# A change to a kernel

A Trainium2 kernel in raw Bass. Each change is traced through the code before it is run; then its result is given, and at the end why.

## The inputs

From the reference program:

~~~python
kernel_name = 'mk_conv_seq_d2_conv_nchw64_4b49e2'
~~~

The reference program's inputs, by name, type and shape:

~~~text
x: float32 [8, 64, 128, 128]
L0_conv_Wq: float32 [64, 64]
L0_conv_bq: float32 [64]
L0_conv_Wk: float32 [64, 64]
L0_conv_bk: float32 [64]
L0_conv_dw0: float32 [64, 1, 5, 1]
L0_conv_bdw0: float32 [64]
L0_conv_pw0: float32 [64, 64]
L0_conv_bpw0: float32 [64]
L0_conv_g0: float32 [64]
L0_conv_be0: float32 [64]
L0_conv_dw1: float32 [64, 1, 1, 5]
L0_conv_bdw1: float32 [64]
L0_conv_pw1: float32 [64, 64]
L0_conv_bpw1: float32 [64]
L0_conv_g1: float32 [64]
L0_conv_be1: float32 [64]
L0_conv_Wh: float32 [64, 128]
L0_conv_bh: float32 [64]
L0_conv_Wo: float32 [64, 64]
L0_conv_bo: float32 [64]
L0_conv_Wp: float32 [64, 64]
L0_conv_bp: float32 [64]
L0_conv_gn: float32 [64]
L0_conv_bn_: float32 [64]
L1_conv_in_proj_w: float32 [256, 64]
L1_conv_conv_w: float32 [128, 4]
L1_conv_conv_b: float32 [128]
L1_conv_x_proj_w: float32 [36, 128]
L1_conv_dt_proj_w: float32 [128, 4]
L1_conv_dt_proj_b: float32 [128]
L1_conv_A_log: float32 [128, 16]
L1_conv_D: float32 [128]
L1_conv_out_proj_w: float32 [64, 128]
L1_conv_proj_w: float32 [64, 64]
L1_conv_proj_b: float32 [64]
L1_conv_ln_g: float32 [64]
L1_conv_ln_b: float32 [64]
~~~

## The kernel

This version passes the check below. Parts that the changes do not touch are left out, as marked.

~~~python
from contextlib import ExitStack
import numpy as np
import concourse.bass as bass
from concourse import mybir
F32 = mybir.dt.float32
BF16 = mybir.dt.bfloat16
ALU = mybir.AluOpType
ACT = mybir.ActivationFunctionType
AX = mybir.AxisListType
LN_EXP = "natural_log_exp_and_others"
P = 128
B, C, H, W = 8, 64, 128, 128
HP, WP = H // 2, W // 2
N = HP * WP
TB = 512
NQ = N // TB
KT = N // P
MAX_ROW_T = 20
PADH = HP + 4
D = 128
S = 16
TAPS = 4
EPS = 1e-5
INV_STD = float(1.0 / np.sqrt(1.0 + 1e-5))
TILES = B * H * W // TB
TPI = TILES // B
PAIRS = TPI // 2
HEAD = 64
TAIL = 576
LAYOUT = [
# ... lines 31 to 44 left out
NCOL = _o
def operand(tile, name):
    o, r, c = AT[name]
    return tile[0:r, o:o + c]
def attention_phase(nc, x, small, sel, zn):
    with ExitStack() as ctx:
        def sb(name, shape, dt=F32):
            return ctx.enter_context(nc.sbuf_tensor(name, shape, dt))
        def psum(name):
            return ctx.enter_context(nc.psum_tensor(name, [P, TB], F32))
        def sem(name):
            return ctx.enter_context(nc.semaphore(name))
# ... lines 57 to 61 left out
        xb = sb("xb", [P, PADH * WP])
        xv = xb[0:64, :].rearrange("p (h w) -> p h w", w=WP)
        xh = xb[64:128, :].rearrange("p (h w) -> p h w", w=WP + 4)
        yc = sb("yc", [P, N])
        yg = sb("yg", [P, N])
        tg = sb("tg", [P, N])
        kf = sb("kf", [P, N])
        qf = sb("qf", [P, N])
        ka = sb("ka", [P, N], BF16)
        qh = sb("qh", [P, N], BF16)
        qm = sb("qm", [P, N], BF16)
        v = sb("v", [P, KT, C + 1])
        sg = sb("sg", [P, TB])
        kb = sb("kb", [P, TB])
        prob = [sb(f"prob{i}", [P, TB]) for i in range(3)]
        mpart = sb("mpart", [P, 32])
        mq = sb("mq", [P, 4])
        osb = sb("osb", [P, TB])
# ... lines 80 to 88 left out
        gsum = sb("gsum", [P, 1])
        gapf = sb("gapf", [P, 1])
        dwq = sb("dwq", [P, 5])
        woq = sb("woq", [64, 64])
# ... lines 93 to 95 left out
        wc = sb("wc", [P, P])
        bqq = sb("bqq", [P, 2])
        st = [psum(f"st{i}") for i in range(2)]
        s1 = [psum(f"s1{i}") for i in range(2)]
# ... lines 100 to 102 left out
        vb = psum("vb")
        zt = zb[:, 0:4 * (C + 1)].rearrange("p (q c) -> p q c", c=C + 1)
# ... lines 105 to 110 left out
        x_in = [sem(f"x_in{i}") for i in range(2)]
        rows_added = sem("rows_added")
        pooled = [sem(f"pooled{i}") for i in range(2)]
        conv_step = sem("conv_step")
        conv_done = sem("conv_done")
        setup_v = sem("setup_v")
        setup_p = sem("setup_p")
        setup_a = sem("setup_a")
        gap_v = sem("gap_v")
        tg_ready = sem("tg_ready")
        q_mm = sem("q_mm")
        k_mm = sem("k_mm")
        sig_done = sem("sig_done")
        kb_done = sem("kb_done")
        kf_done = sem("kf_done")
        kh_done = sem("kh_done")
        ka_done = sem("ka_done")
        v_mm = sem("v_mm")
        v_done = sem("v_done")
        gelu_done = sem("gelu_done")
        ph_mm = sem("ph_mm")
        qf_done = sem("qf_done")
        qh_done = sem("qh_done")
        qm_done = sem("qm_done")
        krow = sem("krow")
# ... lines 136 to 143 left out
        o_done = sem("o_done")
        zt_mm = sem("zt_mm")
        z_step = sem("z_step")
        var_done = sem("var_done")
        ln_step = sem("ln_step")
# ... lines 149 to 153 left out
        def _(sp):
            sp.dma_start(wt[:, :], small).then_inc(small_in, 16)
            sp.wait_ge(zeroed, 3)
            sp.dma_start(zn[0:HEAD, :], zeros[0:HEAD, :]).then_inc(pads_out, 16)
            for i in range(TAIL // 64):
                o = HEAD + B * N + 64 * i
                sp.dma_start(zn[o:o + 64, :], zeros[0:64, :]).then_inc(pads_out, 16)
            def load_x(b, first):
                with sp.Fori(0, 4) as c2:
                    for s in range(2):
                        sp.wait_ge(pooled[s], (b * 4 + c2) * 2)
                        for h in range(2):
                            sp.dma_start(xin[s][64 * h:64 * h + 64, :, :].rearrange("p h w -> p (h w)"),
                                         x[b, :, bass.ds((c2 * 2 + s) * 2048, 2048)]).then_inc(x_in[s], 16)
            def store_zn(b):
                with sp.Fori(0, NQ // 2) as j2:
                    for s in range(2):
                        sp.wait_ge(zn_ready[s], b * (NQ // 2) + j2 + 1)
                        dst = zn[bass.ds(HEAD + b * N + (j2 * 2 + s) * TB, TB), :]
                        sp.dma_start(dst.rearrange("(q p) c -> p q c", p=P),
                                     znb[s][:, :, :]).then_inc(zn_out[s], 16)
            load_x(0, True)
            with sp.Fori(0, B - 1) as b:
                load_x(b + 1, False)
                store_zn(b)
            store_zn(B - 1)
            for s in range(2):
                sp.wait_ge(zn_out[s], 16 * B * NQ // 2)
            sp.wait_ge(pads_out, 16 * (1 + TAIL // 64))
        @block.gpsimd
        def _(pool):
            pool.memset(zeros[:, :], 0.0).then_inc(zeroed, 1)
            pool.memset(xb[:, :], 0.0).then_inc(zeroed, 1)
            pool.memset(v[:, :, C:C + 1], 1.0).then_inc(zeroed, 1)
            pool.wait_ge(zeroed, 3)
            with pool.Fori(0, B) as b:
                pool.wait_ge(v_mm, b * 4)
                pool.wait_ge(tg_ready, b * 2)
                pool.wait_ge(conv_done, b * 2)
                pool.sem_inc(pool_passed, 1)
                with pool.Fori(0, 4) as c2:
                    for s in range(2):
                        c = c2 * 2 + s
                        pool.wait_ge(x_in[s], (b * 4 + c2 + 1) * 32)
                        pool.wait_ge(pooled[1 - s], (b * 4 + c2 + s) * 2)
                        pool.tensor_tensor(rowsum[:, :, :], xin[s][:, 0:16:2, :], xin[s][:, 1:16:2, :],
                                           ALU.add).then_inc(rows_added, 1)
                        pool.wait_ge(rows_added, (b * 4 + c2) * 2 + s + 1)
                        pool.tensor_tensor(xv[:, bass.ds(2 + c * 8, 8), :], rowsum[0:64, :, 0:W:2],
                                           rowsum[0:64, :, 1:W:2], ALU.add).then_inc(pooled[s], 1)
                        pool.tensor_tensor(xh[:, bass.ds(c * 8, 8), 2:2 + WP], rowsum[64:128, :, 0:W:2],
                                           rowsum[64:128, :, 1:W:2], ALU.add).then_inc(pooled[s], 1)
        @block.vector
        def _(dve):
            dve.wait_ge(small_in, 16)
            dve.tensor_scalar(dwq[:, :], w("dw"), 0.25, None, ALU.mult).then_inc(setup_v, 1)
            dve.tensor_scalar(woq[:, :], w("woT"), 0.25, None, ALU.mult).then_inc(setup_v, 1)
            for i in range(2):
                dve.tensor_scalar(sbr[:, i:i + 1], w(f"g{i}"), INV_STD, None, ALU.mult).then_inc(setup_v, 1)
            dve.wait_ge(setup_v, 4)
            for i in range(2):
                dve.tensor_scalar(pws[:, i, :], w(f"pw{i}"), sbr[:, i:i + 1], None, ALU.mult).then_inc(setup_v, 1)
            for i in range(2):
                dve.scalar_tensor_tensor(tbr[:, i, 0:1], w(f"bpw{i}"), sbr[:, i:i + 1], w(f"be{i}"),
                                         ALU.mult, ALU.add).then_inc(setup_v, 1)
            dve.wait_ge(setup_p, 2)
            dve.tensor_scalar(wc[:, :], st[0][:, 0:P], C ** -0.5, None, ALU.mult).then_inc(setup_v, 1)
            dve.tensor_scalar(bqq[:, 0:1], st[1][:, 0:1], w("bh"), C ** -0.5, ALU.add, ALU.mult).then_inc(setup_v, 1)
            def convolutions(b):
                yv = yc[0:64, :].rearrange("p (h w) -> p h w", w=WP)
                yh = yc[64:128, :].rearrange("p (h w) -> p h w", w=WP)
                for k in range(5):
                    iv = xv[:, k:k + HP, :]
                    ih = xh[:, :, k:k + WP]
                    if k == 0:
                        dve.wait_ge(gelu_done, b * NQ)
                        dve.tensor_scalar(yv, iv, dwq[0:64, k:k + 1], None, ALU.mult).then_inc(conv_step, 1)
                        dve.tensor_scalar(yh, ih, dwq[64:128, k:k + 1], None, ALU.mult).then_inc(conv_step, 1)
                    else:
                        done = conv_done if k == 4 else conv_step
                        dve.wait_ge(conv_step, b * 8 + 2 * k)
                        dve.scalar_tensor_tensor(yv, iv, dwq[0:64, k:k + 1], yv, ALU.mult,
                                                 ALU.add).then_inc(done, 1)
                        dve.scalar_tensor_tensor(yh, ih, dwq[64:128, k:k + 1], yh, ALU.mult,
                                                 ALU.add).then_inc(done, 1)
            def maxima(g):
                for t in range(32):
                    dve.wait_ge(s1_mm, g * 32 + t + 1)
                    dve.tensor_reduce(mpart[:, t:t + 1], s1[t % 2][:, :], AX.X, ALU.max).then_inc(s1_max, 1)
                    if t % 8 == 7:
                        qb = t // 8
                        dve.wait_ge(s1_max, g * 32 + t + 1)
                        if t == 7:
                            dve.wait_ge(mrow_mm, g)
                        dve.tensor_reduce(mq[:, qb:qb + 1], mpart[:, t - 7:t + 1], AX.X,
                                          ALU.max).then_inc(mq_done, 1)
            def normalise(b, j2, s):
                g = b * NQ + j2 * 2 + s
                dve.wait_ge(zt_mm, g + 1)
                dve.reciprocal(rden[:, :], zt[:, :, C]).then_inc(z_step, 1)
                dve.wait_ge(z_step, g * 9 + 1)
                for qb in range(4):
                    vq = v[:, bass.ds((j2 * 2 + s) * 4 + qb, 1), 0:C].rearrange("p a c -> p (a c)")
                    dve.scalar_tensor_tensor(z[:, qb, :], zt[:, qb, 0:C], rden[:, qb:qb + 1], vq,
                                             ALU.mult, ALU.add).then_inc(z_step, 1)
                for qb in range(4):
                    dve.wait_ge(z_step, g * 9 + 2 + qb)
                    dve.bn_stats(stats[:, qb, :], z[:, qb, :]).then_inc(z_step, 1)
                dve.wait_ge(z_step, g * 9 + 9)
                dve.sem_inc(dve_passed, 1)
                for qb in range(4):
                    dve.bn_aggr(mv[:, qb, :], stats[:, qb, :]).then_inc(var_done, 1)
                dve.wait_ge(rstd_done, g + 1)
                dve.wait_ge(var_done, g * 4 + 4)
                for qb in range(4):
                    dve.tensor_scalar(zn1[:, qb, :], z[:, qb, :], mv[:, qb, 0:1], rstd[:, qb:qb + 1],
                                      ALU.subtract, ALU.mult).then_inc(ln_step, 1)
                dve.wait_ge(ln_step, g * 5 + 4)
                dve.tensor_tensor(zn2[:, :, :], zn1[:, :, :], w("gn").unsqueeze(1).broadcast_to([P, 4, C]),
                                  ALU.mult).then_inc(ln_step, 1)
                dve.wait_ge(ln_step, g * 5 + 5)
                dve.wait_ge(zn_out[s], (b * (NQ // 2) + j2) * 16)
                dve.tensor_tensor(znb[s][:, :, :], zn2[:, :, :], w("bn").unsqueeze(1).broadcast_to([P, 4, C]),
                                  ALU.add).then_inc(zn_ready[s], 1)
            with dve.Fori(0, B) as b:
                for s in range(2):
                    dve.wait_ge(pooled[s], (b + 1) * 8)
                dve.tensor_reduce(gsum[0:64, :], xv[:, 2:2 + HP, :], AX.XY, ALU.add).then_inc(gap_v, 1)
                dve.tensor_reduce(gsum[64:128, :], xh[:, :, 2:2 + WP], AX.XY, ALU.add).then_inc(gap_v, 1)
                dve.wait_ge(gap_v, b * 3 + 2)
                dve.tensor_scalar(gapf[:, :], gsum[:, :], 1.0 / (16 * N), None, ALU.mult).then_inc(gap_v, 1)
                convolutions(b)
                with dve.Fori(0, NQ) as ch:
                    g = b * NQ + ch
                    cols = bass.ds(ch * TB, TB)
                    dve.wait_ge(sig_done, g + 1)
                    dve.wait_ge(k_mm, g + 1)
                    dve.scalar_tensor_tensor(kb[:, :], st[1][:, :], w("bk"), sg[:, :], ALU.add,
                                             ALU.mult).then_inc(kb_done, 1)
                    dve.wait_ge(kb_done, g + 1)
                    dve.tensor_tensor(kf[:, cols], kb[:, :], tg[:, cols], ALU.add).then_inc(kf_done, 1)
                    dve.wait_ge(kh_done, g + 1)
                    dve.tensor_tensor(ka[64:128, cols], kf[64:128, cols], ka[64:128, cols],
                                      ALU.subtract).then_inc(ka_done, 1)
                dve.wait_ge(ka_done, (b + 1) * NQ)
                dve.memset(kf[64:65, :], 1.0).then_inc(krow, 1)
                with dve.Fori(0, 4) as c:
                    dve.wait_ge(v_mm, b * 4 + c + 1)
                    dve.tensor_tensor(v[:, bass.ds(c * 8, 8), 0:C], vb[:, :].rearrange("p (t c) -> p t c", c=C),
                                      w("bo").unsqueeze(1).broadcast_to([P, 8, C]), ALU.add).then_inc(v_done, 1)
                with dve.Fori(0, NQ) as ch:
                    g = b * NQ + ch
                    cols = bass.ds(ch * TB, TB)
                    dve.wait_ge(qh_done, g + 1)
                    dve.tensor_tensor(qm[:, cols], qf[:, cols], qh[:, cols], ALU.subtract).then_inc(qm_done, 1)
                maxima(b * NQ)
                with dve.Fori(0, NQ // 2 - 1) as j2:
                    for s in range(2):
                        maxima(b * NQ + j2 * 2 + s + 1)
                        normalise(b, j2, s)
                maxima(b * NQ + NQ - 1)
                normalise(b, NQ // 2 - 1, 0)
                normalise(b, NQ // 2 - 1, 1)
        @block.scalar
        def _(act):
            def exps(g, next_cols):
                for t in range(KT):
                    if t == MAX_ROW_T and next_cols is not None:
                        max_row(g + 1, next_cols)
                    act.wait_ge(st_mm, g * KT + t + 1)
                    if t >= 3:
                        act.wait_ge(pv_mm, g * KT + t - 2)
                    act.activation(prob[t % 3][:, :], st[t % 2][:, :], ACT.Exp).then_inc(exp_done, 1)
            def max_row(g, cols):
                act.wait_ge(mrow_mm, g + 1)
                act.mul(qf[64:65, cols], rb[0:1, :], -1.0).then_inc(mrow_done, 1)
            def outputs(g):
                act.wait_ge(pv_mm, (g + 1) * KT)
                act.copy(osb[0:C + 1, :], ob[0:C + 1, :]).then_inc(o_done, 1)
            def rstds(g):
                act.wait_ge(var_done, g * 4 + 4)
                act.activation(lnv[:, :], mv[:, :, 1], ACT.Ln, bias=w("eps")).then_inc(setup_a, 1)
                act.wait_ge(setup_a, g + 1)
                act.activation(rstd[:, :], lnv[:, :], ACT.Exp, scale=-0.5).then_inc(rstd_done, 1)
            act.wait_ge(small_in, 16)
            with act.Fori(0, B) as b:
                act.wait_ge(gap_v, b * 3 + 3)
                tv = tg[0:64, :].rearrange("p (h w) -> p h w", w=WP)
                th = tg[64:128, :].rearrange("p (h w) -> p h w", w=WP)
                act.wait_ge(kf_done, b * NQ)
                act.activation(tv, xv[:, 2:2 + HP, :], ACT.Copy, scale=gapf[0:64, :]).then_inc(tg_ready, 1)
                act.activation(th, xh[:, :, 2:2 + WP], ACT.Copy, scale=gapf[64:128, :]).then_inc(tg_ready, 1)
                with act.Fori(0, NQ) as ch:
                    g = b * NQ + ch
                    cols = bass.ds(ch * TB, TB)
                    act.wait_ge(q_mm, g + 1)
                    act.wait_ge(kb_done, g)
                    act.activation(sg[:, :], st[0][:, :], ACT.Sigmoid, bias=w("bq")).then_inc(sig_done, 1)
                    act.wait_ge(kf_done, g + 1)
                    act.copy(ka[:, cols], kf[:, cols]).then_inc(kh_done, 1)
                act.wait_ge(conv_done, b * 2 + 2)
                act.wait_ge(ph_mm, b * NQ)
                with act.Fori(0, NQ) as ch:
                    cols = bass.ds(ch * TB, TB)
                    act.activation(yg[:, cols], yc[:, cols], ACT.Gelu, bias=w("bdw")).then_inc(gelu_done, 1)
                act.wait_ge(setup_v, 10)
                with act.Fori(0, NQ) as ch:
                    g = b * NQ + ch
                    cols = bass.ds(ch * TB, TB)
                    act.wait_ge(ph_mm, g + 1)
                    act.activation(qf[:, cols], s1[0][:, :], ACT.Identity, bias=bqq[:, 0:1]).then_inc(qf_done, 1)
                    act.wait_ge(qf_done, g + 1)
                    act.copy(qh[:, cols], qf[:, cols]).then_inc(qh_done, 1)
                act.preload_act_table_set(LN_EXP)
                act.wait_ge(qm_done, (b + 1) * NQ)
                max_row(b * NQ, slice(0, TB))
                with act.Fori(0, NQ - 1) as j:
                    g = b * NQ + j
                    exps(g, bass.ds((j + 1) * TB, TB))
                    outputs(g)
                    rstds(g)
                g = b * NQ + NQ - 1
                exps(g, None)
                outputs(g)
                rstds(g)
        @block.tensor
        def _(pe):
            pe.wait_ge(small_in, 16)
            pe.wait_ge(setup_v, 8)
            for i in range(2):
                mm = pe.matmul(st[0][64 * i:64 * i + 64, 0:P], pws[:, i, :], w(f"whT{i}"), start=True, stop=True)
            mm.then_inc(setup_p, 1)
            for i in range(2):
                mm = pe.matmul(st[1][:, 0:1], w(f"whT{i}"), tbr[:, i, 0:1], start=(i == 0), stop=(i == 1))
            mm.then_inc(setup_p, 1)
            pe.wait_ge(setup_v, 10)
            def score_block(t, j):
                qb, kc = t // 8, t % 8
                q = bass.ds(j * TB + qb * P, P)
                keys = ka[:, kc * TB:kc * TB + TB]
                pe.matmul(s1[t % 2][:, :], qh[:, q], keys, start=True, stop=False)
                pe.matmul(s1[t % 2][:, :], qm[:, q], keys, start=False, stop=True).then_inc(s1_mm, 1)
            def maxima_blocks(g, j, t):
                pe.wait_ge(s1_max, g * 32 + t - 1) if t >= 2 else pe.wait_ge(s1_max, g * 32)
                score_block(t, j)
            def max_rows(g):
                pe.wait_ge(mq_done, g * 4 + 4)
                pe.wait_ge(mrow_done, g)
                for qb in range(4):
                    mm = pe.matmul(rb[0:1, qb * P:qb * P + P], mq[:, qb:qb + 1], w("ident"),
                                   start=True, stop=True)
                mm.then_inc(mrow_mm, 1)
            def chunk(g, j, ahead):
                pe.wait_ge(mrow_done, g + 1)
                q = qf[0:C + 1, bass.ds(j * TB, TB)]
                for t in range(KT + 2):
                    if t < KT:
                        if t >= 2:
                            pe.wait_ge(exp_done, g * KT + t - 1)
                        pe.matmul(st[t % 2][:, :], kf[0:C + 1, t * P:t * P + P], q,
                                  start=True, stop=True).then_inc(st_mm, 1)
                    if ahead and t < KT // 2:
                        for u in (2 * t, 2 * t + 1):
                            maxima_blocks(g + 1, j + 1, u)
                    if ahead and t == MAX_ROW_T - 2:
                        max_rows(g + 1)
                    if t >= 2:
                        k = t - 2
                        if k == 0:
                            pe.wait_ge(o_done, g)
                        pe.wait_ge(exp_done, g * KT + k + 1)
                        pe.matmul(ob[0:C + 1, :], v[:, k, :], prob[k % 3][:, :], start=(k == 0),
                                  stop=(k == KT - 1)).then_inc(pv_mm, 1)
                pe.wait_ge(o_done, g + 1)
                pe.wait_ge(ln_step, g * 5)
                for qb in range(4):
                    mm = pe.matmul(zt[:, qb, :], osb[0:C + 1, qb * P:qb * P + P], w("wpX"), start=True, stop=True)
                mm.then_inc(zt_mm, 1)
            with pe.Fori(0, B) as b:
                pe.wait_ge(tg_ready, b * 2 + 2)
                pe.sem_inc(pe_passed, 1)
                with pe.Fori(0, NQ) as ch:
                    g = b * NQ + ch
                    cols = bass.ds(ch * TB, TB)
                    pe.wait_ge(sig_done, g)
                    pe.sem_inc(pe_passed, 1)
                    pe.matmul(st[0][:, :], w("wqT"), tg[0:64, cols], start=True, stop=True).then_inc(q_mm, 1)
                    pe.wait_ge(kb_done, g)
                    pe.sem_inc(pe_passed, 1)
                    pe.matmul(st[1][:, :], w("wkT"), tg[0:64, cols], start=True, stop=True).then_inc(k_mm, 1)
                pe.wait_ge(zt_mm, b * NQ)
                for c in range(4):
                    pe.wait_ge(v_done, b * 4 + c)
                    for t in range(8):
                        kt = c * 8 + t
                        mm = pe.matmul(vb[:, t * C:t * C + C], xb[0:64, 2 * WP + kt * P:2 * WP + kt * P + P],
                                       woq[:, :], start=True, stop=True)
                    mm.then_inc(v_mm, 1)
                with pe.Fori(0, NQ) as ch:
                    g = b * NQ + ch
                    pe.wait_ge(gelu_done, g + 1)
                    pe.wait_ge(qf_done, g)
                    pe.matmul(s1[0][:, :], wc[:, :], yg[:, bass.ds(ch * TB, TB)], start=True,
                              stop=True).then_inc(ph_mm, 1)
                pe.wait_ge(qm_done, (b + 1) * NQ)
                pe.wait_ge(krow, b + 1)
                pe.wait_ge(v_done, b * 4 + 4)
                for t in range(32):
                    maxima_blocks(b * NQ, 0, t)
                max_rows(b * NQ)
                with pe.Fori(0, NQ - 1) as j:
                    chunk(b * NQ + j, j, True)
                chunk(b * NQ + NQ - 1, NQ - 1, False)
K = 14
LEAD = 4
LAG = 2
def mamba_phase(nc, zn, small, sel, out):
    with ExitStack() as ctx:
        def sb(name, shape, dt=F32):
            return ctx.enter_context(nc.sbuf_tensor(name, shape, dt))
        def psum(name):
            return ctx.enter_context(nc.psum_tensor(name, [P, TB], F32))
        def sem(name):
            return ctx.enter_context(nc.semaphore(name))
# ... lines 478 to 497 left out
        rest = sb("rest", [96, TB])
# ... lines 499 to 540 left out
        v_mm = sem("m_v_mm")
# ... lines 542 to 576 left out
        def _(sp):
            sp.dma_start(wt[:, :], small).then_inc(small_in, 16)
            sp.dma_start(selb[:, :, :].rearrange("p n m -> p (n m)"), sel).then_inc(small_in, 16)
            def load(tau, par):
                for k in range(3):
                    sp.dma_start(zw[par][:, k, :], zn[bass.ds(HEAD + tau * P + 64 * (k - 1), P), :])\
                      .then_inc(zw_in[par], 16)
            sp.sem_inc(out_dma[1], 16)
            load(0, 0)
            load(1, 1)
            for tau in (2, 3):
                sp.wait_ge(zr_done, 2 * tau - 2)
                load(tau, tau % 2)
            with sp.Fori(0, B) as b:
                with sp.Fori(0, PAIRS) as i:
                    for s in range(2):
                        g = b * TPI + i * 2 + s
                        sp.wait_ge(zr_done, g * 2 + 6)
                        load(g + 4, s)
                        sp.wait_ge(add_done, g + 2)
                        sp.dma_start(out[b, :, bass.ds((i * 2 + s) * TB, TB)], ot[s][:, :])\
                          .then_inc(out_dma[s], 16)
            for s in range(2):
                sp.wait_ge(out_dma[s], 16 * (TILES // 2 + s))
            for s in range(2):
                sp.wait_ge(zw_in[s], 48 * (TILES // 2 + 2))
        @block.gpsimd
        def _(pool):
            def prep(n, tau, par, first):
                if n == 9:
                    pool.wait_ge(tv_done, tau + 1)
                    pool.wait_ge(dl_done, tau)
                    pool.tensor_tensor(cv[:, :], ev[:, :], tv[:, :], ALU.subtract).then_inc(cv_done, 1)
                    pool.wait_ge(cv_done, tau + 1)
                    pool.wait_ge(lv_done, tau + 1)
                    pool.tensor_tensor(l2[:, :], lv[:, :], cv[:, :], ALU.add).then_inc(l2_done, 1)
            def post(n, g, s, k):
                if n == 7:
                    residual(g, 1 - s, k)
            def residual(g, par, k):
                pool.wait_ge(so_done, g + 1)
                pool.wait_ge(ures_done, g)
                pool.wait_ge(out_dma[par], k * 16)
                pool.tensor_tensor(ot[par][:, :], so[:, :], ures[par][:, :], ALU.add).then_inc(add_done, 1)
            def step(n, g, first):
                c = g * S + n
                pool.wait_ge(scan_done, c + 1)
                pool.wait_ge(cc_done, c + 1)
                if not first or n >= 4:
                    pool.wait_ge(sum_mm, c - 3)
                pool.tensor_tensor(pr[:, n % 4, :], h[:, n, :], cc[:, n % 8, :], ALU.mult).then_inc(prod_done, 1)
            for n in range(K):
                prep(n, 0, 0, True)
            for n in range(K):
                step(n, 0, True)
                prep(n, 1, 1, True)
            with pool.Fori(0, B) as b:
                with pool.Fori(0, PAIRS) as i:
                    for s in range(2):
                        g = b * TPI + i * 2 + s
                        for n in range(K, S):
                            step(n, g, False)
                        for n in range(K):
                            step(n, g + 1, False)
                            post(n, g, s, b * PAIRS + i)
                            prep(n, g + 2, s, False)
            residual(TILES, 1, TILES // 2)
        @block.vector
        def _(dve):
# ... lines 646 to 648 left out
            dve.wait_ge(small_in, 32)
            dve.tensor_tensor(tapw[:, 0, :], w("inT")[:, 0:P], w("tapA"), ALU.mult).then_inc(ini_v, 1)
            dve.tensor_tensor(tapw[:, 1, :], w("inT")[:, 0:P], w("tapB"), ALU.mult).then_inc(ini_v, 1)
            dve.wait_ge(ini_a, 1)
            dve.tensor_scalar(a[:, :], aexp[:, :], -1.0, None, ALU.mult).then_inc(ini_v, 1)
            dve.wait_ge(ini_p, 3)
            dve.tensor_copy(wdl[:, :], bbank[0][:, 0:P]).then_inc(ini_v, 1)
# ... lines 656 to 659 left out
            def row_weights(tau, par, k, m):
                dve.wait_ge(zw_in[par], (k + 1) * 48)
                dve.wait_ge(u_mm, tau)
                for r in range(2):
                    dve.tensor_tensor(zr[:, 2 * r:2 * r + 2, :, :],
                                      zw[par][:, r:r + 2, :].unsqueeze(2).broadcast_to([P, 2, 2, C]),
                                      rowW[:, m, 2 * r:2 * r + 2].unsqueeze(2).unsqueeze(3)
                                      .broadcast_to([P, 2, 2, C]), ALU.mult).then_inc(zr_done, 1)
            def prep(n, tau, par, k, m, first):
                if n == 1:
# ... lines 670 to 679 left out
                if n == 8:
# ... lines 681 to 684 left out
                    dve.wait_ge(cv_done, tau)
                    dve.tensor_scalar(tv[:, :], ev[:, :], 1.0, -1.0, ALU.add, ALU.add).then_inc(tv_done, 1)
                if n == 10:
                    dve.wait_ge(mid_done, tau + 1)
                    dve.tensor_tensor(bcs[par][32:64, :], rest[32:64, :], bcs[par][32:64, :], ALU.subtract)\
                       .then_inc(bcs_done, 1)
                if n == 11:
                    dve.wait_ge(rv_done, tau + 1)
                    dve.wait_ge(l2_done, tau + 1)
                    if not first:
                        dve.wait_ge(da_done, (tau - 1) * S)
                    dve.tensor_tensor(dl[par][:, :], l2[:, :], rv[:, :], ALU.add).then_inc(dl_done, 1)
                    dve.wait_ge(dl_done, tau + 1)
                    dve.wait_ge(xc_done, tau + 1)
                    dve.tensor_tensor(du[par][:, :], dl[par][:, :], xc[par][:, :], ALU.mult).then_inc(du_done, 1)
                if n == 13:
                    row_weights(tau + 1, 1 - par, k + par, m + 1)
            def post(n, g, s):
# ... lines 703 to 706 left out
                if n == 2:
                    dve.wait_ge(sum_mm, (g + 1) * S)
                    dve.scalar_tensor_tensor(ya[:, :], xc[s][:, :], w("Dv"), ybank[:, :], ALU.mult,
                                             ALU.add).then_inc(ya_done, 1)
                    dve.wait_ge(ya_done, g + 1)
                    dve.wait_ge(pc_mm, g)
                    dve.tensor_tensor(yb[:, :], ya[:, :], sz[s][:, :], ALU.mult).then_inc(yb_done, 1)
                if n == 12:
                    dve.wait_ge(rs_done, g + 1)
                    dve.wait_ge(so_done, g + 1)
                    dve.scalar_tensor_tensor(qn[:, :], pbank[0:64, :], pbc[:, :], rs[:, :], ALU.add,
                                             ALU.mult).then_inc(qn_done, 1)
            def inputs(n, g, par, first):
                if not first or n >= 4:
                    dve.wait_ge(scan_done, g * S + n - 3)
                dve.wait_ge(bb_mm, g * S + n + 1)
                if n == 0:
                    dve.wait_ge(du_done, g + 1)
                dve.tensor_tensor(db[:, n % 4, :], bbank[n % 2][:, :], du[par][:, :], ALU.mult)\
                   .then_inc(db_done, 1)
            def step(n, g, par, first, fresh):
# ... lines 728 to 736 left out
                dve.tensor_tensor_scan(h[:, n, :], da[:, n % 8, :], db[:, n % 4, :], h[:, n, TB - 1:TB],
                                       ALU.mult, ALU.add).then_inc(scan_done, 1)
            row_weights(0, 0, 0, 0)
            for n in range(K):
# ... lines 741 to 756 left out
        def _(act):
# ... lines 758 to 761 left out
            def prep(n, tau, par, first):
                if n == 2:
# ... lines 764 to 766 left out
                    if not first:
                        act.wait_ge(hist_done, tau * 2)
                    act.copy(u2[par][0:64, 2:2 + TB], ubank[0:64, :]).then_inc(u2_done, 1)
                    act.copy(u2[par][64:128, 3:3 + TB], ubank[64:128, :]).then_inc(u2_done, 1)
                if n == 4:
                    act.wait_ge(conv_mm, tau + 1)
                    if not first:
                        act.wait_ge(ya_done, tau - 1)
                    act.activation(xc[par][:, :], vbank[:, :], ACT.Silu, bias=w("convb")).then_inc(xc_done, 1)
                    act.wait_ge(z_mm, tau + 1)
                    if not first:
# ... lines 778 to 782 left out
                if n == 7:
                    act.wait_ge(v_mm, tau + 1)
                    act.activation(av[:, :], vbank[:, :], ACT.Abs, bias=w("dtb")).then_inc(abs_done, 1)
                    act.wait_ge(bc_mm, tau + 1)
# ... lines 787 to 799 left out
            def finish(g):
                act.wait_ge(qn_done, g)
                act.wait_ge(add_done, g)
                act.activation(so[:, :], qn[:, :], ACT.Silu, bias=w("lnb"), scale=w("lng")).then_inc(so_done, 1)
# ... lines 804 to 815 left out
            def decay(n, g, par, first):
                c = g * S + n
                if n == 0:
                    act.wait_ge(dl_done, g + 1)
                if not first or n >= 8:
                    act.wait_ge(scan_done, c - 7)
                act.activation(da[:, n % 8, :], dl[par][:, :], ACT.Exp, scale=a[:, n:n + 1]).then_inc(da_done, 1)
            def copy_c(n, g, first):
                c = g * S + n
                act.wait_ge(cc_mm, c + 1)
                if not first or n >= 8:
                    act.wait_ge(prod_done, c - 7)
                act.copy(cc[:, n % 8, :], cbank[n % 2][:, :]).then_inc(cc_done, 1)
            def step(n, g, par, first):
                if n + LEAD < S:
                    copy_c(n + LEAD, g, first)
                    decay(n + LEAD, g, par, first)
                else:
                    copy_c(n + LEAD - S, g + 1, False)
                    decay(n + LEAD - S, g + 1, 1 - par, False)
# ... lines 836 to 895 left out
            def spread_b(n, g, par, first):
                if not first or n >= 2:
                    pe.wait_ge(db_done, g * S + n - 1)
                pe.matmul(bbank[n % 2][:, :], selb[:, n, :], bcs[par][:, :], start=True, stop=True)\
                  .then_inc(bb_mm, 1)
            def spread_c(n, g, par, first):
                if n == 0:
                    pe.wait_ge(bcs_done, g + 1)
                    pe.wait_ge(mid_done, g + 1)
                if not first or n >= 2:
                    pe.wait_ge(cc_done, g * S + n - 1)
                pe.matmul(cbank[n % 2][:, :], selb[:, S + n, :], bcs[par][:, :], start=True, stop=True)\
                  .then_inc(cc_mm, 1)
            def add_state(n, g):
                pe.wait_ge(prod_done, g * S + n + 1)
                if n == 0:
                    pe.wait_ge(ya_done, g)
                pe.matmul(ybank[:, :], w("ident"), pr[:, n % 4, :], start=(n == 0), stop=(n == S - 1))\
                  .then_inc(sum_mm, 1)
# ... lines 915 to 946 left out
def program(nc, x, small, sel, out):
    zn = nc.dram_tensor("zn_tokens", (HEAD + B * N + TAIL, C), F32, kind="Internal").ap()
    attention_phase(nc, x, small, sel, zn)
    mamba_phase(nc, zn, small, sel, out)
# ... lines 951 to 977 left out
def kernel(**inputs):
# ... lines 979 to 992 left out
    tap = l1("conv_w")
# ... lines 994 to 1016 left out
    args = [nc.dram_tensor(n, v.shape, mybir.dt.from_np(v.dtype), kind="ExternalInput").ap()
            for n, v in arrays.items()]
    out = nc.dram_tensor("out", (B, C, H * W), F32, kind="ExternalOutput").ap()
# ... lines 1020 to 1023 left out
~~~

## The check

Each version is built for the chip and then run in the instruction-level simulator with its race detector on. The run must end, and the outputs must be finite and agree with the reference within bounds. A version can fail by a data race, a semaphore race, a deadlock, NaN or inf, wrong values, a read of memory that it has not written, or a refusal by the build. The simulator fills memory that was never written with NaN and refuses most reads of bytes that still belong to an earlier tile. The race detector takes semaphore waits and drains, with what follows from them, as order. Queue order serves between TensorE's matmuls and transposes, except in the row-tile case below; on another engine it does not order a compute instruction's write after an earlier compute instruction's read, whatever the distance. It also counts as data races, when nothing orders them, two engines on one PSUM bank and 32-partition quadrant, reads included; two matmuls from different row tiles of one tiling mode into one bank and quadrant; and two Pool instructions in which different Q7 cores both read or both write the same 16 partitions, the cores being counted from each operand's start partition. A wait on an engine's compute instruction covers its earlier compute instructions. Most reads of SBUF or PSUM bytes last written under another tensor's name are refused, padding included.

## Change 1, to the kernel above

~~~diff
--- before.py
+++ after.py
@@ -71,7 +71,7 @@
         qh = sb("qh", [P, N], BF16)
         qm = sb("qm", [P, N], BF16)
         v = sb("v", [P, KT, C + 1])
-        sg = sb("sg", [P, TB])
+        sg = [sb(f"sg{i}", [P, TB]) for i in range(2)]
         kb = sb("kb", [P, TB])
         prob = [sb(f"prob{i}", [P, TB]) for i in range(3)]
         mpart = sb("mpart", [P, 32])
@@ -111,8 +111,9 @@
         x_in = [sem(f"x_in{i}") for i in range(2)]
         rows_added = sem("rows_added")
         pooled = [sem(f"pooled{i}") for i in range(2)]
-        conv_step = sem("conv_step")
-        conv_done = sem("conv_done")
+        tap_v = sem("tap_v")
+        tap_x = sem("tap_x")
+        tap_h = sem("tap_h")
         setup_v = sem("setup_v")
         setup_p = sem("setup_p")
         setup_a = sem("setup_a")
@@ -121,7 +122,7 @@
         q_mm = sem("q_mm")
         k_mm = sem("k_mm")
         sig_done = sem("sig_done")
-        kb_done = sem("kb_done")
+        kb_done = [sem(f"kb_done{i}") for i in range(2)]
         kf_done = sem("kf_done")
         kh_done = sem("kh_done")
         ka_done = sem("ka_done")
@@ -129,7 +130,7 @@
         v_done = sem("v_done")
         gelu_done = sem("gelu_done")
         ph_mm = sem("ph_mm")
-        qf_done = sem("qf_done")
+        qf_done = [sem(f"qf_done{i}") for i in range(2)]
         qh_done = sem("qh_done")
         qm_done = sem("qm_done")
         krow = sem("krow")
@@ -187,9 +188,10 @@
             pool.memset(v[:, :, C:C + 1], 1.0).then_inc(zeroed, 1)
             pool.wait_ge(zeroed, 3)
             with pool.Fori(0, B) as b:
-                pool.wait_ge(v_mm, b * 4)
+                pool.wait_ge(tap_h, b * 5)
+                pool.wait_ge(v_mm, b * NQ)
                 pool.wait_ge(tg_ready, b * 2)
-                pool.wait_ge(conv_done, b * 2)
+                pool.wait_ge(tap_v, b * NQ * 5)
                 pool.sem_inc(pool_passed, 1)
                 with pool.Fori(0, 4) as c2:
                     for s in range(2):
@@ -203,6 +205,21 @@
                                            rowsum[0:64, :, 1:W:2], ALU.add).then_inc(pooled[s], 1)
                         pool.tensor_tensor(xh[:, bass.ds(c * 8, 8), 2:2 + WP], rowsum[64:128, :, 0:W:2],
                                            rowsum[64:128, :, 1:W:2], ALU.add).then_inc(pooled[s], 1)
+                yh = yc[64:128, :].rearrange("p (h w) -> p h w", w=WP)
+                pool.wait_ge(pooled[0], (b + 1) * 8)
+                pool.wait_ge(pooled[1], (b + 1) * 8)
+                pool.wait_ge(gelu_done, b * NQ)
+                pool.wait_ge(ph_mm, b * NQ)
+                pool.wait_ge(setup_v, 4)
+                for k in range(5):
+                    tap = dwq[64:128, k:k + 1].unsqueeze(2).broadcast_to([64, HP, WP])
+                    to = yh if k == 0 else yg[64:128, :].rearrange("p (h w) -> p h w", w=WP)
+                    if k >= 2:
+                        pool.wait_ge(tap_h, b * 5 + k)
+                    pool.tensor_tensor(to, xh[:, :, k:k + WP], tap, ALU.mult).then_inc(tap_h if k == 0 else tap_x, 1)
+                    if k > 0:
+                        pool.wait_ge(tap_x, b * 4 + k)
+                        pool.tensor_tensor(yh, yh, to, ALU.add).then_inc(tap_h, 1)
         @block.vector
         def _(dve):
             dve.wait_ge(small_in, 16)
@@ -219,23 +236,17 @@
             dve.wait_ge(setup_p, 2)
             dve.tensor_scalar(wc[:, :], st[0][:, 0:P], C ** -0.5, None, ALU.mult).then_inc(setup_v, 1)
             dve.tensor_scalar(bqq[:, 0:1], st[1][:, 0:1], w("bh"), C ** -0.5, ALU.add, ALU.mult).then_inc(setup_v, 1)
-            def convolutions(b):
-                yv = yc[0:64, :].rearrange("p (h w) -> p h w", w=WP)
-                yh = yc[64:128, :].rearrange("p (h w) -> p h w", w=WP)
+            def vertical(b, ch):
+                yv = yc[0:64, bass.ds(ch * TB, TB)].rearrange("p (h w) -> p h w", w=WP)
                 for k in range(5):
-                    iv = xv[:, k:k + HP, :]
-                    ih = xh[:, :, k:k + WP]
+                    rows = xv[:, bass.ds(ch * 8 + k, 8), :]
                     if k == 0:
                         dve.wait_ge(gelu_done, b * NQ)
-                        dve.tensor_scalar(yv, iv, dwq[0:64, k:k + 1], None, ALU.mult).then_inc(conv_step, 1)
-                        dve.tensor_scalar(yh, ih, dwq[64:128, k:k + 1], None, ALU.mult).then_inc(conv_step, 1)
+                        dve.tensor_scalar(yv, rows, dwq[0:64, 0:1], None, ALU.mult).then_inc(tap_v, 1)
                     else:
-                        done = conv_done if k == 4 else conv_step
-                        dve.wait_ge(conv_step, b * 8 + 2 * k)
-                        dve.scalar_tensor_tensor(yv, iv, dwq[0:64, k:k + 1], yv, ALU.mult,
-                                                 ALU.add).then_inc(done, 1)
-                        dve.scalar_tensor_tensor(yh, ih, dwq[64:128, k:k + 1], yh, ALU.mult,
-                                                 ALU.add).then_inc(done, 1)
+                        dve.wait_ge(tap_v, (b * NQ + ch) * 5 + k)
+                        dve.scalar_tensor_tensor(yv, rows, dwq[0:64, k:k + 1], yv, ALU.mult,
+                                                 ALU.add).then_inc(tap_v, 1)
             def maxima(g):
                 for t in range(32):
                     dve.wait_ge(s1_mm, g * 32 + t + 1)
@@ -279,47 +290,52 @@
                 for s in range(2):
                     dve.wait_ge(pooled[s], (b + 1) * 8)
                 dve.tensor_reduce(gsum[0:64, :], xv[:, 2:2 + HP, :], AX.XY, ALU.add).then_inc(gap_v, 1)
-                dve.tensor_reduce(gsum[64:128, :], xh[:, :, 2:2 + WP], AX.XY, ALU.add).then_inc(gap_v, 1)
-                dve.wait_ge(gap_v, b * 3 + 2)
-                dve.tensor_scalar(gapf[:, :], gsum[:, :], 1.0 / (16 * N), None, ALU.mult).then_inc(gap_v, 1)
-                convolutions(b)
-                with dve.Fori(0, NQ) as ch:
-                    g = b * NQ + ch
-                    cols = bass.ds(ch * TB, TB)
-                    dve.wait_ge(sig_done, g + 1)
-                    dve.wait_ge(k_mm, g + 1)
-                    dve.scalar_tensor_tensor(kb[:, :], st[1][:, :], w("bk"), sg[:, :], ALU.add,
-                                             ALU.mult).then_inc(kb_done, 1)
-                    dve.wait_ge(kb_done, g + 1)
-                    dve.tensor_tensor(kf[:, cols], kb[:, :], tg[:, cols], ALU.add).then_inc(kf_done, 1)
-                    dve.wait_ge(kh_done, g + 1)
-                    dve.tensor_tensor(ka[64:128, cols], kf[64:128, cols], ka[64:128, cols],
-                                      ALU.subtract).then_inc(ka_done, 1)
+                dve.wait_ge(gap_v, b * 3 + 1)
+                for half in range(2):
+                    dve.tensor_scalar(gapf[64 * half:64 * half + 64, :], gsum[0:64, :], 1.0 / (16 * N), None,
+                                      ALU.mult).then_inc(gap_v, 1)
+                with dve.Fori(0, NQ // 2) as c2:
+                    for s in range(2):
+                        ch = c2 * 2 + s
+                        g = b * NQ + ch
+                        cols = bass.ds(ch * TB, TB)
+                        vertical(b, ch)
+                        dve.wait_ge(sig_done, g + 1)
+                        dve.wait_ge(k_mm, g + 1)
+                        dve.scalar_tensor_tensor(kb[:, :], s1[s][:, :], w("bk"), sg[s][:, :], ALU.add,
+                                                 ALU.mult).then_inc(kb_done[s], 1)
+                        dve.wait_ge(kb_done[s], b * (NQ // 2) + c2 + 1)
+                        dve.tensor_tensor(kf[:, cols], kb[:, :], tg[:, cols], ALU.add).then_inc(kf_done, 1)
+                        dve.wait_ge(v_mm, g + 1)
+                        dve.tensor_tensor(v[:, bass.ds(ch * 4, 4), 0:C],
+                                          vb[:, 0:4 * C].rearrange("p (t c) -> p t c", c=C),
+                                          w("bo").unsqueeze(1).broadcast_to([P, 4, C]), ALU.add).then_inc(v_done, 1)
+                        dve.wait_ge(kh_done, g + 1)
+                        dve.tensor_tensor(ka[64:128, cols], kf[64:128, cols], ka[64:128, cols],
+                                          ALU.subtract).then_inc(ka_done, 1)
                 dve.wait_ge(ka_done, (b + 1) * NQ)
                 dve.memset(kf[64:65, :], 1.0).then_inc(krow, 1)
-                with dve.Fori(0, 4) as c:
-                    dve.wait_ge(v_mm, b * 4 + c + 1)
-                    dve.tensor_tensor(v[:, bass.ds(c * 8, 8), 0:C], vb[:, :].rearrange("p (t c) -> p t c", c=C),
-                                      w("bo").unsqueeze(1).broadcast_to([P, 8, C]), ALU.add).then_inc(v_done, 1)
                 with dve.Fori(0, NQ) as ch:
                     g = b * NQ + ch
                     cols = bass.ds(ch * TB, TB)
                     dve.wait_ge(qh_done, g + 1)
                     dve.tensor_tensor(qm[:, cols], qf[:, cols], qh[:, cols], ALU.subtract).then_inc(qm_done, 1)
                 maxima(b * NQ)
+                maxima(b * NQ + 1)
                 with dve.Fori(0, NQ // 2 - 1) as j2:
                     for s in range(2):
-                        maxima(b * NQ + j2 * 2 + s + 1)
+                        maxima(b * NQ + j2 * 2 + s + 2)
                         normalise(b, j2, s)
-                maxima(b * NQ + NQ - 1)
                 normalise(b, NQ // 2 - 1, 0)
                 normalise(b, NQ // 2 - 1, 1)
         @block.scalar
         def _(act):
-            def exps(g, next_cols):
+            def exps(g, next_cols, rest):
                 for t in range(KT):
                     if t == MAX_ROW_T and next_cols is not None:
                         max_row(g + 1, next_cols)
+                    if t == KT - 6 and rest:
+                        rstds(g - 1)
                     act.wait_ge(st_mm, g * KT + t + 1)
                     if t >= 3:
                         act.wait_ge(pv_mm, g * KT + t - 2)
@@ -329,6 +345,7 @@
                 act.mul(qf[64:65, cols], rb[0:1, :], -1.0).then_inc(mrow_done, 1)
             def outputs(g):
                 act.wait_ge(pv_mm, (g + 1) * KT)
+                act.wait_ge(zt_mm, g)
                 act.copy(osb[0:C + 1, :], ob[0:C + 1, :]).then_inc(o_done, 1)
             def rstds(g):
                 act.wait_ge(var_done, g * 4 + 4)
@@ -343,37 +360,43 @@
                 act.wait_ge(kf_done, b * NQ)
                 act.activation(tv, xv[:, 2:2 + HP, :], ACT.Copy, scale=gapf[0:64, :]).then_inc(tg_ready, 1)
                 act.activation(th, xh[:, :, 2:2 + WP], ACT.Copy, scale=gapf[64:128, :]).then_inc(tg_ready, 1)
-                with act.Fori(0, NQ) as ch:
-                    g = b * NQ + ch
-                    cols = bass.ds(ch * TB, TB)
-                    act.wait_ge(q_mm, g + 1)
-                    act.wait_ge(kb_done, g)
-                    act.activation(sg[:, :], st[0][:, :], ACT.Sigmoid, bias=w("bq")).then_inc(sig_done, 1)
-                    act.wait_ge(kf_done, g + 1)
-                    act.copy(ka[:, cols], kf[:, cols]).then_inc(kh_done, 1)
-                act.wait_ge(conv_done, b * 2 + 2)
+                with act.Fori(0, NQ // 2) as c2:
+                    for s in range(2):
+                        ch = c2 * 2 + s
+                        g = b * NQ + ch
+                        cols = bass.ds(ch * TB, TB)
+                        act.wait_ge(q_mm, g + 1)
+                        act.wait_ge(kb_done[s], b * (NQ // 2) + c2)
+                        act.activation(sg[s][:, :], st[s][:, :], ACT.Sigmoid, bias=w("bq")).then_inc(sig_done, 1)
+                        act.wait_ge(kf_done, g + 1)
+                        act.copy(ka[:, cols], kf[:, cols]).then_inc(kh_done, 1)
+                act.wait_ge(tap_v, (b + 1) * NQ * 5)
+                act.wait_ge(tap_h, (b + 1) * 5)
                 act.wait_ge(ph_mm, b * NQ)
                 with act.Fori(0, NQ) as ch:
                     cols = bass.ds(ch * TB, TB)
                     act.activation(yg[:, cols], yc[:, cols], ACT.Gelu, bias=w("bdw")).then_inc(gelu_done, 1)
                 act.wait_ge(setup_v, 10)
-                with act.Fori(0, NQ) as ch:
-                    g = b * NQ + ch
-                    cols = bass.ds(ch * TB, TB)
-                    act.wait_ge(ph_mm, g + 1)
-                    act.activation(qf[:, cols], s1[0][:, :], ACT.Identity, bias=bqq[:, 0:1]).then_inc(qf_done, 1)
-                    act.wait_ge(qf_done, g + 1)
-                    act.copy(qh[:, cols], qf[:, cols]).then_inc(qh_done, 1)
+                with act.Fori(0, NQ // 2) as c2:
+                    for s in range(2):
+                        g = b * NQ + c2 * 2 + s
+                        cols = bass.ds((c2 * 2 + s) * TB, TB)
+                        act.wait_ge(ph_mm, g + 1)
+                        act.activation(qf[:, cols], s1[s][:, :], ACT.Identity, bias=bqq[:, 0:1])\
+                           .then_inc(qf_done[s], 1)
+                        act.wait_ge(qf_done[s], b * (NQ // 2) + c2 + 1)
+                        act.copy(qh[:, cols], qf[:, cols]).then_inc(qh_done, 1)
                 act.preload_act_table_set(LN_EXP)
                 act.wait_ge(qm_done, (b + 1) * NQ)
                 max_row(b * NQ, slice(0, TB))
-                with act.Fori(0, NQ - 1) as j:
+                exps(b * NQ, slice(TB, 2 * TB), False)
+                outputs(b * NQ)
+                with act.Fori(1, NQ - 1) as j:
                     g = b * NQ + j
-                    exps(g, bass.ds((j + 1) * TB, TB))
+                    exps(g, bass.ds((j + 1) * TB, TB), True)
                     outputs(g)
-                    rstds(g)
                 g = b * NQ + NQ - 1
-                exps(g, None)
+                exps(g, None, True)
                 outputs(g)
                 rstds(g)
         @block.tensor
@@ -403,7 +426,13 @@
                     mm = pe.matmul(rb[0:1, qb * P:qb * P + P], mq[:, qb:qb + 1], w("ident"),
                                    start=True, stop=True)
                 mm.then_inc(mrow_mm, 1)
-            def chunk(g, j, ahead):
+            def project(g):
+                pe.wait_ge(o_done, g + 1)
+                pe.wait_ge(ln_step, g * 5)
+                for qb in range(4):
+                    mm = pe.matmul(zt[:, qb, :], osb[0:C + 1, qb * P:qb * P + P], w("wpX"), start=True, stop=True)
+                mm.then_inc(zt_mm, 1)
+            def chunk(g, j, ahead, behind):
                 pe.wait_ge(mrow_done, g + 1)
                 q = qf[0:C + 1, bass.ds(j * TB, TB)]
                 for t in range(KT + 2):
@@ -417,6 +446,8 @@
                             maxima_blocks(g + 1, j + 1, u)
                     if ahead and t == MAX_ROW_T - 2:
                         max_rows(g + 1)
+                    if behind and t == 3:
+                        project(g - 1)
                     if t >= 2:
                         k = t - 2
                         if k == 0:
@@ -424,46 +455,40 @@
                         pe.wait_ge(exp_done, g * KT + k + 1)
                         pe.matmul(ob[0:C + 1, :], v[:, k, :], prob[k % 3][:, :], start=(k == 0),
                                   stop=(k == KT - 1)).then_inc(pv_mm, 1)
-                pe.wait_ge(o_done, g + 1)
-                pe.wait_ge(ln_step, g * 5)
-                for qb in range(4):
-                    mm = pe.matmul(zt[:, qb, :], osb[0:C + 1, qb * P:qb * P + P], w("wpX"), start=True, stop=True)
-                mm.then_inc(zt_mm, 1)
             with pe.Fori(0, B) as b:
                 pe.wait_ge(tg_ready, b * 2 + 2)
                 pe.sem_inc(pe_passed, 1)
-                with pe.Fori(0, NQ) as ch:
+                for ch in range(NQ):
                     g = b * NQ + ch
-                    cols = bass.ds(ch * TB, TB)
-                    pe.wait_ge(sig_done, g)
+                    cols = slice(ch * TB, ch * TB + TB)
+                    pe.wait_ge(kb_done[ch % 2], b * (NQ // 2) + ch // 2)
                     pe.sem_inc(pe_passed, 1)
-                    pe.matmul(st[0][:, :], w("wqT"), tg[0:64, cols], start=True, stop=True).then_inc(q_mm, 1)
-                    pe.wait_ge(kb_done, g)
+                    pe.matmul(st[ch % 2][:, :], w("wqT"), tg[0:64, cols], start=True, stop=True).then_inc(q_mm, 1)
+                    pe.matmul(s1[ch % 2][:, :], w("wkT"), tg[0:64, cols], start=True, stop=True).then_inc(k_mm, 1)
+                    pe.wait_ge(v_done, g)
                     pe.sem_inc(pe_passed, 1)
-                    pe.matmul(st[1][:, :], w("wkT"), tg[0:64, cols], start=True, stop=True).then_inc(k_mm, 1)
-                pe.wait_ge(zt_mm, b * NQ)
-                for c in range(4):
-                    pe.wait_ge(v_done, b * 4 + c)
-                    for t in range(8):
-                        kt = c * 8 + t
-                        mm = pe.matmul(vb[:, t * C:t * C + C], xb[0:64, 2 * WP + kt * P:2 * WP + kt * P + P],
-                                       woq[:, :], start=True, stop=True)
+                    for t in range(4):
+                        o = 2 * WP + (ch * 4 + t) * P
+                        mm = pe.matmul(vb[:, t * C:t * C + C], xb[0:64, o:o + P], woq[:, :], start=True, stop=True)
                     mm.then_inc(v_mm, 1)
-                with pe.Fori(0, NQ) as ch:
-                    g = b * NQ + ch
-                    pe.wait_ge(gelu_done, g + 1)
-                    pe.wait_ge(qf_done, g)
-                    pe.matmul(s1[0][:, :], wc[:, :], yg[:, bass.ds(ch * TB, TB)], start=True,
-                              stop=True).then_inc(ph_mm, 1)
+                with pe.Fori(0, NQ // 2) as c2:
+                    for s in range(2):
+                        ch = c2 * 2 + s
+                        pe.wait_ge(gelu_done, b * NQ + ch + 1)
+                        pe.wait_ge(qf_done[s], b * (NQ // 2) + c2)
+                        pe.matmul(s1[s][:, :], wc[:, :], yg[:, bass.ds(ch * TB, TB)], start=True,
+                                  stop=True).then_inc(ph_mm, 1)
                 pe.wait_ge(qm_done, (b + 1) * NQ)
                 pe.wait_ge(krow, b + 1)
-                pe.wait_ge(v_done, b * 4 + 4)
+                pe.wait_ge(v_done, (b + 1) * NQ)
                 for t in range(32):
                     maxima_blocks(b * NQ, 0, t)
                 max_rows(b * NQ)
-                with pe.Fori(0, NQ - 1) as j:
-                    chunk(b * NQ + j, j, True)
-                chunk(b * NQ + NQ - 1, NQ - 1, False)
+                chunk(b * NQ, 0, True, False)
+                with pe.Fori(1, NQ - 1) as j:
+                    chunk(b * NQ + j, j, True, True)
+                chunk(b * NQ + NQ - 1, NQ - 1, False, True)
+                project(b * NQ + NQ - 1)
 K = 14
 LEAD = 4
 LAG = 2
~~~

### Trace

1. Hunks in order.
- `sg` becomes two [P, 512] fp32 tiles, 2 KiB more per partition.
- `conv_step`/`conv_done` give way to `tap_v`, `tap_x`, `tap_h`; `kb_done` and `qf_done` become pairs.
- Pool: new waits at the top of the batch, and the horizontal taps into `yc[64:128]` with scratch `yg[64:128]`.
- DVE: `vertical(b, ch)` works per chunk of 8 rows. `gsum` is rows 0:64 only, and `gapf` is filled twice from it.
- DVE: keys are read from `s1[s]`, `v` from `vb[:, 0:4*C]`, and maxima run two groups ahead.
- ACT: `rstds(g - 1)` moves into `exps(g)` at t=26, `outputs` waits on `zt_mm`, and sigmoid and Identity alternate banks.
- PE: q into `st[ch%2]`, k into `s1[ch%2]`, v into `vb`. `project(g-1)` sits in chunk g at t=3, and the last one after the loop.

2. Semaphore counts. NQ=8. `tap_v` rises 5 per chunk, 40 per batch, against `b * NQ * 5` and `(b * NQ + ch) * 5 + k`: at b=0, ch=1, k=1 the wait is 6, the first tap's count. `tap_h` rises 1+4=5 per batch and `tap_x` rises 4. `gap_v` rises 1+2=3, against `b * 3 + 1` and `b * 3 + 3`. `v_mm` and `v_done` rise 8 per batch, against `b * NQ`, g and g+1. `kb_done[s]` and `qf_done[s]` rise 4 per batch. All match.

3. Pool taps. k=0 writes `yh` (tap_h 1). k=1 writes the scratch (tap_x 1), and the wait `tap_x >= b * 4 + 1` also covers k=0, so the add sees both operands. k=2 waits tap_h 2, which is the k=1 add, before overwriting the scratch. k=4 waits tap_h 4 and ends at 5. Every operand starts at partition 64, so each Q7 core keeps its own partitions from one instruction to the next. The pooled `xh` is covered by both `pooled` waits at (b+1)*8. `dwq` is the first of four increments, and DVE itself waits on 4 before issuing more. The `tap` shape [64,1,1] broadcasts to [64,64,64], all in SBUF, which is legal on Pool.

4. Does Pool overwrite something live? `yc[64:128]` was read by the previous Gelu: `gelu_done, b * NQ`. `yg[64:128]` was read by the previous PE pass: `ph_mm, b * NQ`. Gelu in turn writes `yg` only after `tap_h, (b + 1) * 5`. The next pooling overwrites `xv` and `xh`. Readers are DVE `gsum` and ACT (`tg_ready`), the vertical taps (`tap_v`), PE (`v_mm`) and Pool (`tap_h`), and all five are waited. Closed.

5. Vertical taps. ch=7, k=4 reads rows 60 to 67, and PADH is 68. The output is 8*64=512 columns. Each k waits on the previous one, and k=0 waits on the old Gelu. Inputs both start at partition 0.

6. `gsum`. Both halves of `xin` load the same x, so both sums hold the same values. Reading partitions 0:64 and writing 64:128 is one input in one quadrant and an output in another. The Trainium skill does not list that as an error. `gsum[64:128]` has no reader now. Overwriting `gapf` comes after the prior batch's `sig_done` waits, which follow ACT's reads.

7. Key/value pass on PE, ch=0..7. For ch=2, PE waits `kb_done[0] >= b*4+1`. DVE's key op waited on sigmoid for that chunk, so both ACT's read of `st[0]` and DVE's read of `s1[0]` are finished. `vb` is rewritten after `v_done >= g`. ACT reads `st[s]` while DVE reads `s1[s]`: different banks. At ch=0 of a new batch, `st` was drained because the last value product waited on exp_done for all 32. `s1` was drained because `max_rows` of the last group waited on its `mq_done`. In batch 0, `setup_v, 10` covers the setup reads.
`sg[s]` is overwritten after `kb_done[s] >= b*4+c2`. `kb` is overwritten after `kh_done`, which follows `kf_done`. Closed.

8. The removed `pe.wait_ge(zt_mm, b * NQ)` before the value projection: could `v` be overwritten while in use? DVE writes `v` after `v_mm >= g+1`, and PE completes matmuls in order, so old value products are done. DVE's own reads of `v` in `normalise` are before waited `z_step` and `ln_step` values. Four `start=True` matmuls in one bank use disjoint columns and accumulate nothing.

9. Identity pass. PE writes `s1[s]` for queries at ch=0 and 1 with `qf_done[s] >= b*4`. Are the last key reads of `s1` done? Gelu follows ACT's `kf_done` wait for ch=7, which follows both key reads, and PE waits on `gelu_done`. Then `maxima_blocks` follows `qm_done` for all chunks, so Identity's reads are done.

10. Attention pipeline, deadlock. DVE order: M0, M1, M2, N0, M3, N1, ... M7, N5, N6, N7. PE: blocks for M(g+1) lie in chunk g, and N(g-1) needs `project(g-1)` in chunk g at t=3. That projection waits `ln_step >= (g-1)*5`, meaning N(g-2) is done through its `zn2` multiply.
- N(g-2) needs M(g), issued in chunk g-1, and `rstds(g-2)`, in exps(g-1) at t=26. Both are earlier.
- At exps(g) t=26, `rstds(g-1)` waits N(g-1)'s `var_done`. That needs M(g+1), whose blocks end at t=15, and the projection at t=3. PE has issued both by the time ACT is at 26.
- PE at t=18 needs `mq_done` of M(g+1), which does not wait for N(g-1).
- g=7: no look-ahead, N6 follows N5, and `project(6)` is at t=3. `project(7)` needs N6, which needs rstds(6) inside exps(7). No cycle.

11. SP runs `load_x(b + 1)` before `store_zn(b)`. Pooling of b+1 needs only batch b's taps, v_mm and tg_ready, all before batch b's normalise. Pool's blocking taps for b+1 come after its pooling, so SP gets through.

12. Buffers of the delayed projection. `osb` is overwritten by `outputs(g)` after `zt_mm >= g`, so `project(g-1)` has read it. `zt` is overwritten after N(g-1)'s products. `ob` restarts after `o_done >= g`. `lnv`, `mv` and `rstd` keep one-at-a-time order, since N(g-1) finishes before N(g)'s `bn_aggr`, and `rstds` waits on that.

13. N(g-1) on DVE can now overlap `max_rows(g+1)`, so would `rb` share a bank with `zt`? The declarations are among the omitted lines. `rb[0:1]` uses columns 0 to 511, a full bank, and `zt` uses 260 columns of `zb`, so they do not fit one bank. `ob` is used over all 512 columns too. With three omitted lines, the total of eight banks fits. Closed as far as printed.

14. Maxima: `mq` reuse waits `mrow_mm, g`. For M1, `max_rows(0)` is issued before chunk 0. `mpart` reuse is ordered because chunk g starts after `mrow_done >= g+1`, which follows the previous `mq_done`. Growth of 2 KiB and three semaphores is small.

15. Weighing. No fault was found. The riskiest new access is Pool's scratch in `yg[64:128]`, closed by `pool.wait_ge(ph_mm, b * NQ)` and ACT's `tap_h` wait. Next is `rstds` in the middle of `exps`, closed by the block order of step 10. What remains is the unseen declarations. The forecast is a pass.

Verdict before the run: it passes the check (chance of passing: 86 in 100).

### Result

The version passed the check.

## Why change 1 passed

A near version failed with a data race:

~~~text
RaceCondition: Serialization hazard (Pool instruction with Q7 core 0 reading SBUF partitions 64-79 then Pool instruction with Q7 core 4 reading SBUF partitions 64-79): the earlier instruction is Pool instruction #44 and engine Pool is only synchronized with Pool instructions through #43 when the current instruction issues; two Q7 cores both reading, or both writing, the same 16 SBUF partitions at the same time can corrupt data and hang the Pool engine (seen on trn2 hardware). Make the Pool engine wait for the earlier instruction's completion before it issues the current one.
Earlier instruction:
[cut]
~~~

From that version to this one:

~~~diff
--- before.py
+++ after.py
@@ -189,4 +189,5 @@
             pool.wait_ge(zeroed, 3)
             with pool.Fori(0, B) as b:
+                pool.wait_ge(tap_h, b * 5)
                 pool.wait_ge(v_mm, b * NQ)
                 pool.wait_ge(tg_ready, b * 2)
~~~

The easiest place to break is the seam between Pool's horizontal taps and the next batch's pooling. The last tap add, `pool.tensor_tensor(yh, yh, to, ALU.add).then_inc(tap_h, 1)`, has operands starting at partition 64, so Q7 core 0 reads partitions 64-79. The next batch opens with the `rowsum` add over `xin[s]`, whose operands start at partition 0, so core 4 reads those same partitions.

`pool.wait_ge(tap_h, b * 5)` keeps them apart. Each batch adds 1 + 4 = 5 to `tap_h`, so the wait needs the previous batch's final add. Inside the tap loop the highest `tap_h` wait is `b * 5 + 4` and the last `tap_x` wait covers only the multiply. The waits on `v_mm`, `tg_ready` and `tap_v` do not cover that add either.

The near version differs only by lacking this line. Its message names core 0, then core 4, both reading 64-79, with synchronisation one instruction short at #44. The operands are cut off, so the pair is likely the last tap add and the first `rowsum` add.

The deciding rule is in the message and the check: two cores may not both read the same 16 partitions unordered. Within pooling, `rows_added` and `pooled[1 - s]` guard the same change of start partition.

On a chip. No chip run of this version is shown, and a pass in the simulator leaves that open.

The trace in hindsight. The forecast was right, but its reasons only partly cover the real risk. Step 3 tested core ownership only among the taps: "Every operand starts at partition 64". It did not carry the test to the next batch's `rowsum` add, which starts at partition 0. Step 4 credits the deciding `tap_h` wait, but only for overwriting `xh`. Step 15 ranks the `yg[64:128]` scratch as riskiest, whereas the near failure lies at the batch seam.

Step 10's order of maxima, projection and `rstds` recounts correctly (blocks end at t=15, `max_rows` at 18, `rstds` at 26), and the completed run settles its deadlock doubt. Step 13 rested partly on left-out bank declarations; the run met no bank conflict.

To carry over. When a change adds Pool instructions on operands starting at partition 64 beside ones starting at 0, check each pair, neighbouring or not, the loop's wrap to the next trip included, for a wait that covers the earlier instruction or an explicit drain wherever different Q7 cores both read or both write the same 16 partitions.
